# A change to a kernel

A Trainium2 kernel in raw Bass. Each change is traced through the code before it is run; then its result is given, and at the end why.

## The inputs

The reference program's inputs, by name, type and shape:

~~~text
x: float32 [2, 128, 64, 64]
L0_conv_g1: float32 [128]
L0_conv_be1: float32 [128]
L0_conv_g2: float32 [128]
L0_conv_be2: float32 [128]
L0_conv_g3: float32 [128]
L0_conv_be3: float32 [128]
L0_conv_g4: float32 [128]
L0_conv_be4: float32 [128]
L0_conv_qkv_w: float32 [384, 128]
L0_conv_qkv_b: float32 [384]
L0_conv_rpb: float32 [4, 13, 13]
L0_conv_proj_w: float32 [128, 128]
L0_conv_proj_b: float32 [128]
L0_conv_w1: float32 [128, 128]
L0_conv_bl1: float32 [128]
L0_conv_w2: float32 [128, 128]
L0_conv_bl2: float32 [128]
L0_conv_w3: float32 [128, 128]
L0_conv_bl3: float32 [128]
L1_attn_W: float32 [384, 128]
L1_attn_b: float32 [384]
L1_ffn_router_w: float32 [128, 8]
L1_ffn_router_b: float32 [8]
L1_ffn_expert_w: float32 [8, 128, 128]
L1_ffn_expert_b: float32 [8, 128]
~~~

## The kernel

This version passes the check below. Parts that the changes do not touch are left out, as marked.

~~~python
from contextlib import ExitStack
import numpy as np
import concourse.bass as bass
from concourse import mybir
F32 = mybir.dt.float32
BF16 = mybir.dt.bfloat16
ALU = mybir.AluOpType
ACT = mybir.ActivationFunctionType
AX_X = mybir.AxisListType.X
B, C, H, W = 2, 128, 64, 64
TOK = H * W
HEADS, DH, K = 4, 32, 7
GROUPS = 32
NE = 8
P = 128
R = K // 2
QR, QC = 4, 8
KR, KC = QR + 2 * R, QC + 2 * R
NK = KR * KC
PW = W + 2 * R
PADT = 4
YH = H + 2 * PADT
KH = H + 2 * R
# ... lines 24 to 26 left out
STRIPS = W // QC
# ... lines 28 to 31 left out
BLK = 512
BROWS = BLK // W
NBLK = B * TOK // BLK
T = BLK // P
FAR = -1.0e30
VEC = ["g1", "be1", "g2", "be2", "g3", "be3", "g4", "be4", "bq", "bk", "bv", "bp", "bl1", "bl3", "lbq", "lbk"]
# ... lines 38 to 50 left out
def build(nc, x, kept, prep, rows, rpb, laT, expw, rw, rb, expb, out):
    ctx = ExitStack()
    with ctx:
# ... lines 54 to 56 left out
        def ps(stack, name, shape=(P, 512), dt=F32):
            return stack.enter_context(nc.psum_tensor(name, list(shape), dt))
# ... lines 59 to 66 left out
        WP, ident, groupavg, center, causal = (keep[:, len(VEC) + k * P:len(VEC) + (k + 1) * P] for k in range(5))
# ... lines 68 to 78 left out
        Y = sb(ctx, "Y", [P, B, YH, PW])
# ... lines 80 to 88 left out
        with ExitStack() as mem:
# ... lines 90 to 149 left out
            def _(sp):
# ... lines 151 to 162 left out
                for cc, c0 in enumerate((0, QC, W - QC)):
                    for qc in range(QC):
                        start = min(max(c0 + qc - R, 0), W - K)
                        at, idx = start - (c0 - R), start - (c0 + qc) + K - 1
# ... lines 167 to 169 left out
                for rc, r0 in enumerate((0, QR, H - QR)):
                    for qr in range(QR):
                        start = min(max(r0 + qr - R, 0), H - K)
                        at, idx = start - (r0 - R), start - (r0 + qr) + K - 1
# ... lines 174 to 180 left out
            def _(pool):
# ... lines 182 to 185 left out
                for b in range(B):
                    nc.gpsimd.memset(Y[:, b, 0:PADT, :], 0.0).then_inc(pads_set, 1)
                    nc.gpsimd.memset(Y[:, b, PADT + H:YH, :], 0.0).then_inc(pads_set, 1)
                    nc.gpsimd.memset(Y[:, b, PADT:PADT + H, 0:R], 0.0).then_inc(pads_set, 1)
                    nc.gpsimd.memset(Y[:, b, PADT:PADT + H, R + W:PW], 0.0).then_inc(pads_set, 1)
                    nc.gpsimd.memset(KEY[:, b, 0:R, :], 0.0).then_inc(pads_set, 1)
                    nc.gpsimd.memset(KEY[:, b, R + H:KH, :], 0.0).then_inc(pads_set, 1)
                    nc.gpsimd.memset(KEY[:, b, R:R + H, 0:R], 0.0).then_inc(pads_set, 1)
                    nc.gpsimd.memset(KEY[:, b, R:R + H, R + W:PW], 0.0).then_inc(pads_set, 1)
# ... lines 195 to 217 left out
            def _(act):
# ... lines 219 to 229 left out
                def normalise(i, par, d):
                    j, b = shift(i, par + d)
                    if exists(j):
                        m = B * j + b
                        wait(act, r_turned, m - 1)
                        nc.scalar.activation(rslot[:, b, :], X[:, b, bass.ds(j * BLK, BLK)], ACT.Identity,
# ... lines 236 to 246 left out
                def store_y(i, par):
                    j, b = shift(i, par - 3)
                    if exists(j):
                        m = B * j + b
                        wait(act, y_turned, m + 1)
                        nc.scalar.activation(Y[:, b, bass.ds(j * BROWS + PADT, BROWS), R:R + W],
                                             TB[b][:].rearrange("p (r c) -> p r c", c=W), ACT.Copy).then_inc(y_stored, 1)
                def store_k(i, par):
                    j, b = shift(i, par - 4)
                    if exists(j):
                        m = B * j + b
                        wait(act, k_made, m + 1)
                        nc.scalar.activation(KEY[:, b, bass.ds(j * BROWS + R, BROWS), R:R + W],
                                             KP[b][:].rearrange("p (r c) -> p r c", c=W), ACT.Identity,
# ... lines 261 to 274 left out
            def _(dve):
# ... lines 276 to 336 left out
                def stats(i, par):
                    j, b = shift(i, par)
                    if exists(j):
                        m = B * j + b
                        wait(dve, r_turned, m + 1)
                        wait(dve, y_mv, T * (m - 1))
                        for t in range(T):
                            nc.vector.bn_stats(tstat[:, b, t, :], TA[par][:, t * P:(t + 1) * P]).then_inc(y_stats, 1)
                        wait(dve, y_ready, T // 2 * (m - 1))
                        wait(dve, y_nb, m - 1)
                        wait(dve, y_stats, T * (m + 1))
                        settle(dve, passed["dve"])
                        for t in range(T):
                            nc.vector.bn_aggr(tmv[:, b, t, :], tstat[:, b, t, :]).then_inc(y_mv, 1)
                        wait(dve, y_mv, T * m + T)
                        wait(dve, y_rstd, m - 1)
                        nc.vector.tensor_scalar_add(tve[:, b, :], tmv[:, b, :, 1], 1e-5).then_inc(y_ve, 1)
# ... lines 354 to 366 left out
                def steps(i):
                    for par in range(4):
                        apply(i, par)
                        stats(i, par)
# ... lines 371 to 374 left out
            def _(pe):
                mm = nc.tensor.matmul
# ... lines 377 to 379 left out
                mm(wq_be, wqkv_in[:, 0, :], v("be1"), start=True, stop=True)
                mm(wk_be, wqkv_in[:, 1, :], v("be1"), start=True, stop=True)
                mm(wv_be, wqkv_in[:, 2, :], v("be1"), start=True, stop=True)
                mm(w1_be, w123_in[:, 0, :], v("be2"), start=True, stop=True)
                mm(w3_be, w123_in[:, 2, :], v("be4"), start=True, stop=True).then_inc(prep_cols, 1)
                pe.wait_ge(w_scaled, 2)
                mm(w1c_ps, center, w1g[:], start=True, stop=True)
                mm(w3c_ps, center, w3g[:], start=True, stop=True).then_inc(prep_mat, 1)
                pe.wait_ge(cols_done, 5)
                mm(wp_bv, WP, bvc[:], start=True, stop=True).then_inc(prep_bv, 1)
                pe.wait_ge(w1c_done, 2)
                mm(wpz_ps, wp_in, w1c[:], start=True, stop=True).then_inc(prep_mat, 1)
                pe.wait_ge(bpc_done, 1)
                rp = row_ps.rearrange("p (k c) -> p k c", k=3)
                mm(rp[:, 0, :], bvc[:], WP, start=True, stop=True)
                mm(rp[:, 1, :], bpc[:], w1c[:], start=True, stop=True)
                mm(rp[:, 2, :], v("be3"), w123_in[:, 1, :], start=True, stop=True).then_inc(prep_rows, 1)
                pe.wait_ge(gn_mom, 2)
                pe.wait_ge(rows_done, 3)
                mm(gsum, groupavg, mom[:].rearrange("p b s -> p (b s)"), start=True, stop=True).then_inc(gn_avg, 1)
# ... lines 400 to 402 left out
                def turn_r(i, par):
                    j, b = shift(i, par)
                    if exists(j):
# ... lines 406 to 409 left out
                        for t in range(T):
                            ins = nc.tensor.transpose(TA[par][:, t * P:(t + 1) * P], rslot[:, b, t * P:(t + 1) * P], ident)
                        ins.then_inc(r_turned, 1)
                def turn_y(i, par):
                    j, b = shift(i, par - 2)
                    if exists(j):
# ... lines 416 to 419 left out
                        for t in range(T):
                            ins = nc.tensor.transpose(TB[b][:, t * P:(t + 1) * P], yn[:, b, t * P:(t + 1) * P], ident)
                        ins.then_inc(y_turned, 1)
                def keys(i, par):
                    j, b = shift(i, par - 4)
                    if exists(j):
# ... lines 426 to 428 left out
                        mm(KP[b][:], WK[:], Y[:, b, bass.ds(j * BROWS + PADT, BROWS), R:R + W],
# ... lines 430 to 436 left out
        with ExitStack() as mem:
# ... lines 438 to 440 left out
            S = sb(mem, "S", [P, 2, 2, NK])
# ... lines 442 to 475 left out
            def _(pool):
                nc.gpsimd.memset(FR[:], 0.0).then_inc(frames_zero, 1)
                def table(i, par, d, rc):
                    s, b, m = strip_at(i, par, d)
                    if exists(s):
# ... lines 481 to 483 left out
                        nc.gpsimd.tensor_copy(tcur[:, b, rc:rc + 1, :], tab[:, bass.ds(cls, 1), rc, :]).then_inc(table_ready, 1)
# ... lines 485 to 504 left out
            def _(dve):
                def strip(i, par, d):
                    s, b, m = strip_at(i, par, d)
                    if exists(s):
                        wait(dve, qv_made, 4 * (m - 1))
                        nc.vector.tensor_copy(ystrip[:, b], Y[:, b, :, bass.ds(s * QC, KC)]).then_inc(strip_ready, 1)
# ... lines 511 to 555 left out
            def _(act):
# ... lines 557 to 581 left out
                def store_attn(i, par, d):
                    s, b, m = strip_at(i, par, d)
                    if exists(s):
                        wait(act, pv_done, PAIRS * (m + 1))
                        wait(act, strip_ready, m + 3 if not isinstance(m, int) else min(m + 3, NSTRIP))
                        nc.scalar.activation(Y[:, b, PADT:PADT + H, bass.ds(s * QC + R, QC)],
# ... lines 588 to 604 left out
            def _(pe):
                mm = nc.tensor.matmul
                def queries(i, par, d):
                    s, b, m = strip_at(i, par, d)
                    if exists(s):
                        wait(pe, strip_ready, m + 1)
                        wait(pe, v_ready, 3 * m)
                        mm(QV[0][:], WQ[:], ystrip[:, b, PADT:PADT + H, R:R + QC], start=True, stop=True).then_inc(qv_made, 1)
                def values(i, par, d, group):
                    s, b, m = strip_at(i, par, d)
                    if exists(s):
# ... lines 616 to 619 left out
                        for c in range(VG):
                            ch = VG * group + c
                            ins = mm(QV[VBANK[group]][0:CHK, c * P:(c + 1) * P],
# ... lines 623 to 625 left out
                def scores(i, par, p, d):
                    s, b, m, pp, g = pair_at(i, par, p, d)
                    if exists(s):
                        wait(pe, q_ready, HEADS * (m + 1))
                        wait(pe, scored, 2 * (g - 1))
                        for t in range(2):
                            tile = 2 * pp + t
                            ins = mm(SP[pp % 2][:, t * NK:(t + 1) * NK],
                                     Q[:, b, tile].rearrange("p h q -> p (h q)"),
                                     KEY[:, b, QR * tile:QR * tile + KR, bass.ds(s * QC, KC)], start=True, stop=True)
                        ins.then_inc(s_made, 1)
                def turn(i, par, p, d):
                    s, b, m, pp, g = pair_at(i, par, p, d)
                    if exists(s):
                        wait(pe, normed, g + 1)
                        wait(pe, pt_ready, g - 1)
                        for c in range(2):
                            for t in range(2):
                                at = (2 * c + t) * P
                                ins = nc.tensor.transpose(PP[pp % 2][0:CHK, at:at + P],
                                                          FR[:, pp % 2, (2 * t + c) * CHK:(2 * t + c + 1) * CHK], ident)
                        ins.then_inc(p_turned, 1)
                def weigh(i, par, p, d):
                    s, b, m, pp, g = pair_at(i, par, p, d)
                    if exists(s):
# ... lines 651 to 654 left out
                        for h in range(HEADS):
                            hs = slice(h * DH, (h + 1) * DH)
                            for c in range(2):
                                ins = mm(OP[b][hs, 2 * NQ * pp:2 * NQ * (pp + 1)], V[:, b, pp + c, hs],
                                         PT[:, pp % 2, c, :, hs], start=c == 0, stop=c == 1, tile_position=(0, h * DH))
                        ins.then_inc(pv_done, 1)
                def steps(i):
                    for par in range(2):
                        for p in range(PAIRS):
                            turn(i, par, p, 0)
# ... lines 665 to 678 left out
        with ExitStack() as mem:
            per = {}
            def counter(name, n=1):
                s = sem(name)
                per[name] = (s, n)
                return s
            def done(eng, name, m, n=None):
                s, each = per[name]
                m = min(m, NBLK - 1) if isinstance(m, int) else m
                wait(eng, s, each * m + (each if n is None else n))
            LW = sb(mem, "LW", [P, 3, P])
            EW = sb(mem, "EW", [P, NE * P])
            RW = sb(mem, "RW", [P, NE])
            RB = sb(mem, "RB", [P, NE])
            EBX = sb(mem, "EBX", [T * NE, T, P])
            rank = sb(mem, "rank", [P, T, NE])
# ... lines 695 to 699 left out
            aslot = two("aslot")
            rslot2, xslot, rT, xn, xnT, u, uT, x1b = (
                one(n) for n in ("rslot2", "xslot", "rT", "xn", "xnT", "u", "uT", "x1b"))
            x1, t0, t1 = two("x1"), two("t0"), two("t1")
            tn, tnT, eq, ek, rq, rk, qf, kf, kt, am = (
                one(n) for n in ("tn", "tnT", "eq", "ek", "rq", "rk", "qf", "kf", "kt", "am"))
# ... lines 706 to 708 left out
            td, osum = one("td"), one("osum")
# ... lines 710 to 713 left out
            gate = two("gate", (T, NE))
            gateT = sb(mem, "gateT", [T * NE, B, P])
            lg, is1, w1_, first, lg2, is2, w2_, second, ga, gb = (
                two(n, (T, NE)) for n in ("lg", "is1", "wt1", "first", "lg2", "is2", "wt2", "second", "ga", "gb"))
            top1, best1, top2, best2, gap, e2, dn, g1, g2 = (
                two(n, (T,)) for n in ("top1", "best1", "top2", "best2", "gap", "e2", "dn", "gt1", "gt2"))
            NORMS = {2: "p", 3: "x1", 4: "u", 5: "t0", 6: "t1"}
# ... lines 721 to 728 left out
            M = [ps(mem, f"M{i}") for i in range(2)]
# ... lines 730 to 733 left out
            for name, n in dict(a_copied=1, r_made=1, x_made=1, rt_made=1, rT_ready=1, z1_made=1, xt_made=1, x1_ready=T, x1b_ready=1,
                                xn_ready=T, xn_turned=1, xnT_ready=1, z2_made=1, u_ready=1, u_turned=1, uT_ready=1,
                                z3_made=1, t0_ready=T, p_made=1, tn_ready=T, tn_turned=1, tnT_ready=1, q_made=1,
                                k_made3=1, v_made=1, e_ready=4, v_stored=1, f_ready=2, k_turned=1, kt_ready=1,
                                a_made=1, a_masked=1, num_made=T, state_made=T, state_ready=T, den_ready=2, rden_ready=1,
                                t1_ready=T, td_ready=T, td_turned=1, tdT_ready=1, logits_made=1, gated=1, e2_ready=1,
                                gate_steps=18, g_turned=1, gT_ready=1, eb_made=1, moe_made=2 * T, prods=4 * T, sums=2 * T,
                                chain=4 * T, base_ready=1, osum_ready=1, o_turned=1, oT_ready=1).items():
                counter(name, n)
            for k in NORMS:
                counter(f"stats{k}", T)
# ... lines 745 to 749 left out
            inc = lambda ins, name: ins.then_inc(per[name][0], 1)
            tile = lambda t: slice(t * P, (t + 1) * P)
            NPAIR = NBLK // B
            LAG = dict(pre=0, a=1, b=2, e=3, c=4, g=5, d=6, h=7, o=8)
# ... lines 754 to 766 left out
            def _(sp):
# ... lines 768 to 770 left out
                sp.dma_start(RB[:], rb.broadcast_to([P, NE])).then_inc(lw_in, 16)
                sp.wait_ge(ebx_zero, 1)
                for t in range(T):
                    sp.dma_start(EBX[t * NE:(t + 1) * NE, t, :], expb).then_inc(ebx_in, 16)
                def steps(i):
                    for par in range(2):
                        if s := stream(i, par, "o"):
                            j, b, m = s
                            done(sp, "oT_ready", m)
                            sp.dma_start(out[b][:, bass.ds(j * BLK, BLK)], oT[:, b, :]).then_inc(stored[b], 16)
# ... lines 781 to 784 left out
            def _(pool):
                tt = nc.gpsimd.tensor_tensor
                nc.gpsimd.memset(EBX[:], 0.0).then_inc(ebx_zero, 1)
# ... lines 788 to 792 left out
                for e in range(NE):
                    nc.gpsimd.memset(rank[:, :, e:e + 1], float(NE - e)).then_inc(preset, 1)
# ... lines 795 to 810 left out
                def sums(s, t):
                    if s:
# ... lines 813 to 816 left out
                        done(pool, "osum_ready", m - 2)
                        inc(tt(psum4[:, b, tile(t)], half[:, t % 2, 0, :], half[:, t % 2, 1, :], ALU.add), "sums")
                def steps(i):
                    for par in range(2):
                        pre, a, b_, e, c, g, d, h, o = (stream(i, par, n) for n in LAG)
                        rstd(3, b_, "xn_ready")
# ... lines 823 to 828 left out
                        rstd(2, a, "x1_ready")
                        if b_:
                            j, b, m = b_
                            done(pool, "xt_made", m - 1)
                            inc(tt(xslot[:, b, :], X[:, b, bass.ds(j * BLK, BLK)], b3[:].broadcast_to([P, BLK]), ALU.add),
                                "x_made")
                        sums(h, 3)
                        if h:
                            j, b, m = h
                            done(pool, "chain", m)
                            done(pool, "sums", m)
                            done(pool, "o_turned", m - 1)
                            inc(tt(osum[:, b, :], acc[:, b, :], psum4[:, b, :], ALU.add), "osum_ready")
# ... lines 842 to 844 left out
            def _(act):
                copy = lambda dst, src: nc.scalar.activation(dst, src, ACT.Copy)
# ... lines 847 to 853 left out
                                                     bias=nb[k][:, b, t:t + 1], scale=rs[k][:, b, t:t + 1]), name)
                def evacuate(s, dst, src, made, name, reader, depth=1):
                    if s:
                        j, b, m = s
                        done(act, made, m)
                        done(act, reader, m - depth)
                        inc(copy(dst[:, b, :], src[:]), name)
                def experts(s, t):
                    if s:
                        j, b, m = s
                        done(act, "gated", m)
                        done(act, "moe_made", m, 2 * t + 1)
                        if t >= 2:
                            done(act, "sums", m, 2 * (t - 2) + 1)
                        else:
                            done(act, "sums", m - 1, 2 * (t + 2) + 1)
                        for e in range(4):
                            inc(nc.scalar.activation(prod[:, t % 2, e, :], M[0][:, tile(e)], ACT.Copy,
                                                     scale=gate[:, b, t, e:e + 1]), "prods")
                def features(s, n, bank, made, bias, e, r):
                    if s:
                        j, b, m = s
                        bias = vec[:, VI[bias]:VI[bias] + 1]
                        done(act, made, m)
                        done(act, "f_ready", m - 1)
                        inc(nc.scalar.activation(e[:, b, :], bank[:], ACT.Exp, bias=bias), "e_ready")
                        inc(nc.scalar.activation(r[:, b, :], bank[:], ACT.Relu, bias=bias), "e_ready")
                def running(s, tiles):
                    if s:
                        j, b, m = s
                        for t in tiles:
                            done(act, "state_made", m, t + 1)
                            done(act, "num_made", m, t)
                            inc(copy(state[:, b, (t + 1) % 2, :], SPS[:, b * (P + 1):(b + 1) * (P + 1)]), "state_ready")
                def steps(i):
                    for par in range(2):
# ... lines 890 to 906 stand in the diff
                            done(act, "u_turned", m - 1)
                            done(act, "stats4", m - 1)
                            inc(nc.scalar.activation(u[:, b, :], G[2][:], ACT.Relu), "u_ready")
                        running(g, (2, 3))
                        experts(h, 0)
                        evacuate(e, uT, G[2], "u_turned", "uT_ready", "z3_made")
                        evacuate(c, tnT, G[0], "tn_turned", "tnT_ready", "v_made")
                        apply(3, b_, xn, x1, "xn_ready", "xn_turned")
                        experts(h, 1)
                        features(c, 0, G[0], "q_made", "lbq", eq, rq)
                        evacuate(d, tdT, G[3], "td_turned", "tdT_ready", "moe_made", depth=2)
                        features(c, 1, G[1], "k_made3", "lbk", ek, rk)
                        apply(6, g, td, t1, "td_ready", "td_turned")
                        experts(h, 2)
                        if c:
                            j, b, m = c
# ... lines 923 to 930 stand in the diff
                            done(act, "gate_steps", m, 13)
                            done(act, "gated", m - 2)
                            inc(nc.scalar.activation(e2[:, b, :], gap[:, b, :], ACT.Exp), "e2_ready")
                act.wait_ge(preset, 5)
                over_blocks(act, steps)
            @block.vector
            def _(dve):
                tt, stt, ts = nc.vector.tensor_tensor, nc.vector.scalar_tensor_tensor, nc.vector.tensor_scalar
                def stats(k, s, src, made, between=lambda: None):
                    if s:
                        j, b, m = s
                        done(dve, made, m)
                        done(dve, f"mv{k}", m - 2)
                        for t in range(T):
                            inc(nc.vector.bn_stats(bn[k][:, b, t, :], src(b, t)), f"stats{k}")
                            between()
                        done(dve, f"nb{k}" if k in nb else f"rs{k}", m - 2)
                        done(dve, f"stats{k}", m)
                        settle(dve, passed["dve"])
                        for t in range(T):
                            inc(nc.vector.bn_aggr(mvs[k][:, b, t, :], bn[k][:, b, t, :]), f"mv{k}")
                def experts(s, t, between=lambda: None):
                    if s:
                        j, b, m = s
                        done(dve, "moe_made", m, 2 * t + 2)
                        done(dve, "gated", m)
                        done(dve, "base_ready", m)
                        done(dve, "osum_ready", m - 2)
                    for e in range(4):
                        if s:
                            if e:
                                done(dve, "chain", m, 4 * t + e)
                            inc(stt(acc[:, b, tile(t)], M[1][:, tile(e)], gate[:, b, t, 4 + e:5 + e],
                                    (acc if e else base)[:, b, tile(t)], ALU.mult, ALU.add), "chain")
                        between()
                def gating(s, n):
# ... lines 967 to 969 left out
                    wide = lambda v: v[:, b, :].unsqueeze(2).broadcast_to([P, T, NE])
# ... lines 971 to 980 left out
                    if n == 0:
                        done(dve, "logits_made", m)
                        done(dve, "gated", m - 2)
                        done(dve, "e2_ready", m - 2)
                        ins = tt(lg[:, b], G[3][:, 0:T * NE].rearrange("p (t e) -> p t e", t=T),
                                 RB[:].unsqueeze(1).broadcast_to([P, T, NE]), ALU.add)
                    else:
                        done(dve, "gate_steps", m, n)
                    if 1 <= n <= 5:
                        ins = pick(n - 1, lg, top1, is1, w1_, best1, first)
                    elif n == 6:
                        ins = stt(lg2[:, b], first[:, b], -3.0e38, lg[:, b], ALU.mult, ALU.add)
                    elif 7 <= n <= 11:
                        ins = pick(n - 7, lg2, top2, is2, w2_, best2, second)
                    elif n == 12:
                        ins = tt(gap[:, b, :], top2[:, b, :], top1[:, b, :], ALU.subtract)
                    elif n == 13:
                        done(dve, "e2_ready", m)
                        ins = nc.vector.tensor_scalar_add(dn[:, b, :], e2[:, b, :], 1.0)
                    elif n == 14:
                        ins = nc.vector.reciprocal(g1[:, b, :], dn[:, b, :])
                    elif n == 15:
                        ins = tt(g2[:, b, :], g1[:, b, :], e2[:, b, :], ALU.mult)
                    elif n == 16:
                        ins = tt(ga[:, b], first[:, b], wide(g1), ALU.mult)
                    elif n == 17:
                        ins = tt(gb[:, b], second[:, b], wide(g2), ALU.mult)
                    elif n == 18:
                        done(dve, "prods", m - 2)
                        done(dve, "g_turned", m - 2)
                        done(dve, "chain", m - 2)
                        inc(tt(gate[:, b], ga[:, b], gb[:, b], ALU.add), "gated")
                        return
                    inc(ins, "gate_steps")
                LATE = 13
                def features(s, n, e, r, f):
                    if s:
                        j, b, m = s
                        done(dve, "e_ready", m, 2 * n + 2)
                        done(dve, "a_made", m - 1)
                        done(dve, "num_made", m - 1)
                        inc(stt(f[:, b, :], e[:, b, :], 1.0, r[:, b, :], ALU.min, ALU.add), "f_ready")
# ... lines 1023 to 1030 stand in the diff
                            done(dve, "z1_made", m)
# ... lines 1032 to 1052 stand in the diff
                            done(dve, "rden_ready", m - 2)
                            for n, bank in enumerate((G[3], G[4])):
                                inc(nc.vector.tensor_scalar_add(
                                    den[:, b, 2 * n:2 * n + 2],
                                    bank[:, 0:2 * (P + 1)].rearrange("p (t n) -> p t n", t=2)[:, :, P], 1e-6), "den_ready")
                            done(dve, "den_ready", m)
                            done(dve, "t1_ready", m - 2)
                            inc(nc.vector.reciprocal(rden[:, b, :], den[:, b, :]), "rden_ready")
                            done(dve, "rden_ready", m)
                            done(dve, "base_ready", m - 2)
                            done(dve, "td_ready", m - 2)
                            for t in range(T):
                                bank, at = (G[3], G[4])[t // 2], (t % 2) * (P + 1)
                                inc(stt(t1[:, b, tile(t)], bank[:, at:at + P], rden[:, b, t:t + 1], t0[:, b, tile(t)],
                                        ALU.mult, ALU.add), "t1_ready")
                        experts(h, 0)
                        stats(6, g, lambda b, t: t1[:, b, tile(t)], "t1_ready")
                        if e:
                            j, b, m = e
                            done(dve, "xt_made", m)
                            done(dve, "t0_ready", m - 1)
                            inc(tt(x1b[:, b, :], x1[:, b, :], G[1][:], ALU.add), "x1b_ready")
                            done(dve, "z3_made", m)
                            done(dve, "rs4", m)
                            done(dve, "x1b_ready", m)
                            done(dve, "t1_ready", m - 2)
                            for t in range(T):
                                inc(stt(t0[:, b, tile(t)], G[2][:, tile(t)], rs[4][:, b, t:t + 1], x1b[:, b, tile(t)],
                                        ALU.mult, ALU.add), "t0_ready")
                        experts(h, 1)
                        stats(5, e, lambda b, t: t0[:, b, tile(t)], "t0_ready")
                        features(c, 0, eq, rq, qf)
                        features(c, 1, ek, rk, kf)
                        n = 0
                        def gate_step():
                            nonlocal n
                            if n < LATE:
                                gating(d, n)
                                n += 1
                        experts(h, 2, gate_step)
# ... lines 1093 to 1106 stand in the diff
                            done(dve, "num_made", m - 1)
# ... lines 1108 to 1113 stand in the diff
                dve.wait_ge(lw_in, 64)
                dve.wait_ge(preset, 5 + NE)
                over_blocks(dve, steps)
            @block.tensor
            def _(pe):
                mm, turn = nc.tensor.matmul, nc.tensor.transpose
                def bias(bank, name):
                    mm(bank[:].rearrange("p (t n) -> p t n", t=T), ones3[:],
                       bias3[:, BIAS.index(name)].unsqueeze(1).broadcast_to([96, T, P]), start=True, stop=False,
                       skip_group_check=True)
                def linear(bank, src, b, w, last=True):
                    for t in range(T):
                        ins = mm(bank[:, tile(t)], src[:, b, tile(t)], w, start=False, stop=True, skip_group_check=True)
                    return ins
                def turned(s, bank, src, ready, released, name):
                    if s:
                        j, b, m = s
                        done(pe, ready, m)
                        released(m)
                        for t in range(T):
                            ins = turn(bank[:, tile(t)], src[:, b, tile(t)], ident)
                        inc(ins, name)
                def experts(s, t):
                    if s:
                        j, b, m = s
                        done(pe, "tdT_ready", m)
                        done(pe, "prods", m, 4 * t)
                        inc(mm(M[0][:], tdT[:, b, tile(t)], EW[:, 0:BLK], start=True, stop=True), "moe_made")
                        done(pe, "chain", m, 4 * t)
                        done(pe, "base_ready", m)
                        inc(mm(M[1][:], tdT[:, b, tile(t)], EW[:, BLK:], start=True, stop=True), "moe_made")
                def num(s, tiles):
                    if s:
                        j, b, m = s
                        mine = slice(b * (P + 1), (b + 1) * (P + 1))
                        for t in tiles:
                            out = (G[3], G[4])[t // 2][:, (t % 2) * (P + 1):(t % 2 + 1) * (P + 1)]
                            mm(out, am[:, b, tile(t)], va[:, b, t, :], start=True, stop=False)
                            if t:
                                done(pe, "state_ready", m, t)
                            else:
                                done(pe, "state_ready", m - 1)
                            inc(mm(SPS[:, mine], kt[:, b, tile(t)], va[:, b, t, :], start=False, stop=True,
                                   skip_group_check=True), "state_made")
                            inc(mm(out, qf[:, b, tile(t)], state[:, b, t % 2, :], start=False, stop=True), "num_made")
                def steps(i):
                    for par in range(2):
# ... lines 1161 to 1178 stand in the diff
                            done(pe, "a_masked", m)
                            done(pe, "v_stored", m)
                            done(pe, "gate_steps", m - 2, 1)
# ... lines 1182 to 1195 stand in the diff
                        experts(h, 0)
                        turned(e, G[2], u, "u_ready", lambda m: None, "u_turned")
                        turned(c, G[0], tn, "tn_ready", lambda m: done(pe, "rT_ready", m + 2), "tn_turned")
                        turned(e, G[1], xslot, "x_made", lambda m: done(pe, "x1_ready", m + 1), "xt_made")
                        if e:
                            j, b, m = e
                            done(pe, "uT_ready", m)
                            for t in range(T):
                                ins = mm(G[2][:, tile(t)], uT[:, b, tile(t)], W3[:], start=True, stop=True)
                            inc(ins, "z3_made")
                        experts(h, 1)
                        if c:
                            j, b, m = c
                            done(pe, "tnT_ready", m)
                            inc(mm(G[0][:], LW[:, 0, :], tnT[:, b, :], start=True, stop=True), "q_made")
                        turned(d, G[3], td, "td_ready", lambda m: done(pe, "t1_ready", m + 1), "td_turned")
                        if c:
                            j, b, m = c
                            done(pe, "x1b_ready", m + 1)
                            inc(mm(G[1][:], LW[:, 1, :], tnT[:, b, :], start=True, stop=True), "k_made3")
                        experts(h, 2)
                        if d:
                            j, b, m = d
                            done(pe, "tdT_ready", m)
                            for t in range(T):
                                ins = mm(G[3][:, t * NE:(t + 1) * NE], tdT[:, b, tile(t)], RW[:], start=True, stop=True)
                            inc(ins, "logits_made")
                        if c:
                            j, b, m = c
                            done(pe, "t1_ready", m - 1)
                            bias(G[4], "v")
                            inc(linear(G[4], tnT, b, LW[:, 2, :]), "v_made")
                        if a:
# ... lines 1229 to 1243 stand in the diff
                mm(SPS[:, 0:B * (P + 1)], ones3[:], zero3[:], start=True, stop=True).then_inc(state_zero, 1)
                pe.wait_ge(state_zero, 1)
                over_blocks(pe, steps)
def constants():
    eye = np.eye(P, dtype=np.float32)
    group = np.kron(np.eye(GROUPS), np.full((C // GROUPS, C // GROUPS), GROUPS / C)).astype(np.float32)
    center = (np.eye(P) - np.full((P, P), 1.0 / P)).astype(np.float32)
    causal = np.triu(np.ones((P, P), np.float32))
    return np.concatenate([eye, group, center, causal], axis=1)
def kernel(**inputs):
    import concourse.bacc as bacc
    from concourse.bass_utils import run_bass_kernel_spmd as run
    g = {k: np.asarray(v) for k, v in inputs.items()}
    L0, L1 = "L0_conv_", "L1_"
    qkvb, lab = g[L0 + "qkv_b"], g[L1 + "attn_b"]
    col = {**{n: g[L0 + n] for n in ("g1", "be1", "g2", "be2", "g3", "be3", "g4", "be4", "bl1", "bl3")},
           "bq": qkvb[0:C], "bk": qkvb[C:2 * C], "bv": qkvb[2 * C:], "bp": g[L0 + "proj_b"],
           "lbq": lab[0:C], "lbk": lab[C:2 * C]}
    side = lambda ws: np.stack([w.T for w in ws], axis=1)
    arrays = {
        "x": g["x"].reshape(B, C, TOK),
        "kept": np.concatenate([np.stack([col[n] for n in VEC], axis=1), g[L0 + "proj_w"].T, constants()], axis=1),
        "prep": side(np.split(g[L0 + "qkv_w"], 3) + [g[L0 + "w1"], g[L0 + "w2"], g[L0 + "w3"], g[L0 + "proj_w"].T]),
        "rows": np.stack([g[L0 + "proj_b"], g[L0 + "bl2"], lab[2 * C:]])[None],
        "rpb": g[L0 + "rpb"],
        "laT": side(np.split(g[L1 + "attn_W"], 3)),
        "expw": g[L1 + "ffn_expert_w"].transpose(1, 0, 2).reshape(C, NE * C),
        "rw": g[L1 + "ffn_router_w"],
        "rb": g[L1 + "ffn_router_b"].reshape(1, NE),
        "expb": g[L1 + "ffn_expert_b"],
    }
    arrays = {k: np.ascontiguousarray(v) for k, v in arrays.items()}
    nc = bacc.Bacc("TRN2", target_bir_lowering=False, num_devices=1)
    args = {k: nc.dram_tensor("in_" + k, v.shape, mybir.dt.from_np(v.dtype), kind="ExternalInput").ap()
            for k, v in arrays.items()}
# ... lines 1279 to 1281 left out
    return r.results[0]["out"].reshape(B, C, H, W)
~~~

## The check

Each version is built for the chip and then run in the instruction-level simulator with its race detector on. The run must end, and the outputs must be finite and agree with the reference within bounds. A version can fail by a data race, a semaphore race, a deadlock, NaN or inf, wrong values, a read of memory that it has not written, or a refusal by the build. The simulator fills memory that was never written with NaN and refuses most reads of bytes that still belong to an earlier tile.

## Change 1, to the kernel above

~~~diff
--- before.py
+++ after.py
@@ -890,17 +890,17 @@
                         pre, a, b_, e, c, g, d, h, o = (stream(i, par, n) for n in LAG)
                         evacuate(b_, rT, G[0], "rt_made", "rT_ready", "x1_ready")
                         evacuate(e, xnT, G[2], "xn_turned", "xnT_ready", "z2_made")
+                        running(g, (0, 1))
+                        if h:
+                            j, b, m = h
+                            done(act, "g_turned", m)
+                            done(act, "eb_made", m - 2)
+                            inc(copy(gateT[:, b, :], M[1][0:T * NE, 0:P]), "gT_ready")
                         if o:
                             j, b, m = o
                             done(act, "o_turned", m)
                             wait(act, stored[b], 16 * j)
                             inc(copy(oT[:, b, :], G[4][:]), "oT_ready")
-                        if h:
-                            j, b, m = h
-                            done(act, "g_turned", m)
-                            done(act, "eb_made", m - 2)
-                            inc(copy(gateT[:, b, :], M[1][0:T * NE, 0:P]), "gT_ready")
-                        running(g, (0, 1))
                         if e:
                             j, b, m = e
                             done(act, "z2_made", m)
@@ -923,8 +923,8 @@
                             done(act, "v_made", m)
                             done(act, "num_made", m - 2)
                             inc(copy(va[:, b, :, 0:P], G[4][:].rearrange("p (t n) -> p t n", t=T)), "v_stored")
+                        evacuate(c, kt, G[0], "k_turned", "kt_ready", "state_made")
                         experts(h, 3)
-                        evacuate(c, kt, G[0], "k_turned", "kt_ready", "state_made")
                         apply(5, e, tn, t0, "tn_ready", "tn_turned")
                         if d:
                             j, b, m = d
@@ -1023,8 +1023,10 @@
                 def steps(i):
                     for par in range(2):
                         pre, a, b_, e, c, g, d, h, o = (stream(i, par, n) for n in LAG)
-                        for n in range(LATE, per["gate_steps"][1] + 1):
-                            gating(h, n)
+                        late = list(range(LATE, per["gate_steps"][1] + 1))
+                        def late_gate_step():
+                            if late:
+                                gating(h, late.pop(0))
                         if b_:
                             j, b, m = b_
                             done(dve, "rT_ready", m)
@@ -1032,21 +1034,30 @@
                             done(dve, "rs2", m)
                             done(dve, "xn_ready", m - 2)
                             done(dve, "x1b_ready", m - 2)
-                            for t in range(T):
+                        for t in range(T):
+                            if b_:
                                 inc(stt(x1[:, b, tile(t)], G[1][:, tile(t)], rs[2][:, b, t:t + 1], rT[:, b, tile(t)],
                                         ALU.mult, ALU.add), "x1_ready")
-                        stats(3, b_, lambda b, t: x1[:, b, tile(t)], "x1_ready")
+                            late_gate_step()
+                        stats(3, b_, lambda b, t: x1[:, b, tile(t)], "x1_ready", late_gate_step)
+                        while late:
+                            late_gate_step()
                         if a:
                             j, b, m = a
                             done(dve, "rt_made", m - 1)
                             inc(ts(rslot2[:, b, :], X[:, b, bass.ds(j * BLK, BLK)], gn_scale[:, b:b + 1],
                                    res_bias[:, b:b + 1], ALU.mult, ALU.add), "r_made")
-                        stats(4, e, lambda b, t: u[:, b, tile(t)], "u_ready")
+                        if pre:
+                            j, b, m = pre
+                            done(dve, "z1_made", m - 2)
+                            inc(nc.vector.tensor_copy(aslot[:, b, :].rearrange("p (r c) -> p r c", c=W),
+                                                      Y[:, b, bass.ds(j * BROWS + PADT, BROWS), R:R + W]), "a_copied")
                         if h:
                             j, b, m = h
                             done(dve, "eb_made", m)
                             done(dve, "chain", m - 2)
                             inc(tt(base[:, b, :], t1[:, b, :], M[1][:], ALU.add), "base_ready")
+                        stats(4, e, lambda b, t: u[:, b, tile(t)], "u_ready")
                         if g:
                             j, b, m = g
                             done(dve, "num_made", m)
@@ -1093,14 +1104,6 @@
                         stats(2, a, lambda b, t: G[2][:, tile(t)], "p_made", gate_step)
                         while n < 8:
                             gate_step()
-                        experts(h, 3, gate_step)
-                        gate_step()
-                        if pre:
-                            j, b, m = pre
-                            done(dve, "z1_made", m - 2)
-                            inc(nc.vector.tensor_copy(aslot[:, b, :].rearrange("p (r c) -> p r c", c=W),
-                                                      Y[:, b, bass.ds(j * BROWS + PADT, BROWS), R:R + W]), "a_copied")
-                        gate_step()
                         if c:
                             j, b, m = c
                             done(dve, "a_made", m)
@@ -1108,6 +1111,9 @@
                             inc(tt(am[:, b, :].rearrange("p (t n) -> p t n", t=T),
                                    G[1][:].rearrange("p (t n) -> p t n", t=T),
                                    causal.unsqueeze(1).broadcast_to([P, T, P]), ALU.mult), "a_masked")
+                        experts(h, 3, gate_step)
+                        gate_step()
+                        gate_step()
                         gate_step()
                         while n < LATE:
                             gate_step()
@@ -1161,18 +1167,12 @@
                         pre, a, b_, e, c, g, d, h, o = (stream(i, par, n) for n in LAG)
                         turned(b_, G[0], rslot2, "r_made", lambda m: done(pe, "kt_ready", m - 3), "rt_made")
                         turned(e, G[2], xn, "xn_ready", lambda m: done(pe, "stats2", m + 1), "xn_turned")
-                        turned(o, G[4], osum, "osum_ready", lambda m: done(pe, "v_stored", m + 3), "o_turned")
                         if b_:
                             j, b, m = b_
                             done(pe, "a_copied", m)
                             done(pe, "a_masked", m - 3)
                             bias(G[1], "z1")
                             inc(linear(G[1], aslot, b, WPZ[:]), "z1_made")
-                        if h:
-                            j, b, m = h
-                            done(pe, "gated", m)
-                            done(pe, "chain", m - 1)
-                            inc(turn(M[1][0:T * NE, 0:P], gate[:, b].rearrange("p t e -> p (t e)"), ident), "g_turned")
                         if g:
                             j, b, m = g
                             done(pe, "kt_ready", m)
@@ -1182,14 +1182,20 @@
                         num(g, (0, 1))
                         if h:
                             j, b, m = h
-                            done(pe, "gT_ready", m)
-                            inc(mm(M[1][:], gateT[:, b, :], EBX[:].rearrange("p t n -> p (t n)"), start=True, stop=True),
-                                "eb_made")
+                            done(pe, "gated", m)
+                            done(pe, "chain", m - 1)
+                            inc(turn(M[1][0:T * NE, 0:P], gate[:, b].rearrange("p t e -> p (t e)"), ident), "g_turned")
+                        turned(o, G[4], osum, "osum_ready", lambda m: done(pe, "v_stored", m + 3), "o_turned")
                         if e:
                             j, b, m = e
                             done(pe, "xnT_ready", m)
                             bias(G[2], "z2")
                             inc(linear(G[2], xnT, b, W2[:]), "z2_made")
+                        if h:
+                            j, b, m = h
+                            done(pe, "gT_ready", m)
+                            inc(mm(M[1][:], gateT[:, b, :], EBX[:].rearrange("p t n -> p (t n)"), start=True, stop=True),
+                                "eb_made")
                         if g:
                             done(pe, "oT_ready", g[2] - 3)
                         num(g, (2, 3))
@@ -1229,15 +1235,16 @@
                             j, b, m = a
                             done(pe, "a_copied", m)
                             done(pe, "t0_ready", m - 2)
+                            done(pe, "stats2", m - 1)
                             bias(G[2], "p")
                             inc(linear(G[2], aslot, b, WP), "p_made")
-                        experts(h, 3)
                         turned(c, G[0], kf, "f_ready", lambda m: None, "k_turned")
                         if c:
                             j, b, m = c
                             for t in range(T):
                                 ins = mm(G[1][:, tile(t)], kf[:, b, tile(t)], qf[:, b, tile(t)], start=True, stop=True)
                             inc(ins, "a_made")
+                        experts(h, 3)
                 pe.wait_ge(lw_in, 64)
                 pe.wait_ge(ebx_in, 64)
                 pe.wait_ge(preset, 5)
~~~

### Trace

1. Hunks in order.
- ACT 890: order becomes `running(g,(0,1))`, gateT copy (M[1]), oT copy (G[4]).
- ACT 923: `evacuate` of kt (G[0]) moves before `experts(h,3)`.
- DVE 1023: late gate steps 13 to 18 become `late_gate_step`.
- DVE 1032: late steps interleave with x1 and `stats(3)`; the aslot copy (`a_copied`) moves up from the end of the step; `base` moves before `stats(4)`.
- DVE 1093 and 1108: `a_masked` (G[1] to am) moves before `experts(h,3)`.
- PE 1161 and 1182: order becomes xn turn, z1, `num(0,1)`, g turn (M[1]), o turn (G[4]), z2, eb, `num(2,3)`.
- PE 1229: adds a wait on `stats2`; `experts(h,3)` moves behind the k turn (G[0]) and `a_made` (G[1]).

2. Indices. `stream` is left out. The printed waits fix it: `kt_ready, m - 3` for b_ (lag 2) names c (lag 4) one step earlier. With a step s = 2i+par, a stream has m = s − lag. So pre=s, a=s−1, b_=s−2, e=s−3, c=s−4, g=s−5, d=s−6, h=s−7, o=s−8, with m in 0..15. The moved wait `v_stored, m + 3` for o gives s−5, which is c of step s−1, and agrees.

3. Loop variables on DVE. The `stt` into x1 now alternates with `gating(h, ...)`. Does gating overwrite `b` or `m` of `steps`? It is a separate function whose unpacking is local, and `late_gate_step` binds neither. `inc` reads no `m`. The `stats` lambda takes its own `b`. `late` holds 13..18, six entries; the x1 loop pops four, then `stats` pops two, or the `while` does when b_ is empty (s = 18 onward). All six are issued each step, the same count as before.

4. Same-engine read-after-write. Each late step waits `done(dve, "gate_steps", m, n)`, and `stats` waits `x1_ready` fully before `bn_stats`. No semaphore of these chains was removed.

5. aslot. The DVE copy for m=s writes `aslot[:, b]`, a `two` buffer with b = m mod 2. Readers of the previous content (m−2) are `p_made` (stream a, step s−1) and `z1_made` (stream b_, step s). The wait is `done(dve, "z1_made", m - 2)`, z1 of step s. Is that reachable earlier in the step? DVE already waits `z1_made` for the b_ block of step s at the top. `p_made` of m−2 precedes z1 on PE, and the Trainium skill page "TensorE: Matmul & The Clock Gate" states that matmuls start and end in program order; DVE `stats(2)` also waited on it in step s−1. At s=0 and 1 there is no earlier content; at s=15, z1 of m=13 is awaited. The overwrite is ordered.

6. G[2] and the new wait. Users per step: xn turn, xnT copy, z2, u Relu, u turn, uT copy, z3, t0, p, `stats2`. Before p, `done(pe, "t0_ready", m - 2)` names e of step s. For s=1,2 there is no e, so p of m=1 at s=2 follows `stats2` of m=0 with no xn turn between. In the old code `a_copied` m=1 sat after `stats(2)` of step 1 on DVE and covered it. The moved copy drops that cover, and the added `done(pe, "stats2", m - 1)` restores it by a direct wait. For s≥3 the xn turn waits `stats2, m + 1` = s−2, the same count, so it adds no cycle.

7. Anything else that `a_copied` covered? PE waits it at z1 for m=s−2 and at p for m=s−1. It now marks the early part of step s−1. G[1] before z1: `a_masked, m - 3` exists from s=5. For s=3, z1 of m=1 overwrites G[1] read by x1 of m=0 at step 2. The p of step 2 waits `a_copied` m=1 and, in the new code, `stats2` m=0, both issued on DVE in step 1, so the cover lies elsewhere: the xn turn at s=3 (e, m=0) waits `stats2` m=1, issued on DVE in step 2 after `stats(3)` had waited `x1_ready` m=0. At s=4, G[1] was last read by x1b (e, m=0, step 3); the xn turn waits `stats2` m=2, issued after `done(dve, "x1b_ready", m)`. Both orders hold.

8. Deadlock trace, first half of a middle step.
- PE rt turn needs `r_made` and `kt_ready` from step s−1; ACT rT follows.
- PE xn turn, then ACT xnT. PE z1 needs `a_masked` of step s−1.
- DVE x1 needs `rT_ready`, `z1_made`, `rs2` (pool, from `stats2` of step s−1). Step 13 needs `e2_ready`, last on ACT in step s−1. Step 18 needs counts for m−2.
- PE `num(0,1)` t=1 waits `state_ready`; ACT `running(0,1)` now comes directly after xnT. PE reaches the g turn only after it, so the old ACT order would have cycled; the new one matches.
- g turn waits `gated` (DVE, independent of later PE work) and `chain` m−1; ACT gateT follows.
- o turn waits `osum_ready` from pool in step s−1; ACT oT follows. z2, eb, then `num(2,3)` after `oT_ready, g[2] - 3` = s−8.
- DVE `base` needs `eb_made`, which is ahead of `num(2,3)` and waits on no DVE work behind `base`. `stats(4)` needs ACT u, from z2. Every wait points backwards.

9. Second half. PE: `experts(h,2)`, logits, v, p, k turn, `a_made`, `experts(h,3)`. ACT: `experts(h,2)`, va, kt, `experts(h,3)`. kt waits `k_turned` and `state_made` m−1 = g of step s, both earlier on PE. PE `experts(h,3)` needs `prods` 12 and `chain` 12, from the third expert round on ACT and DVE. DVE: `experts(h,2)`, `stats(2)`, gate steps to 8, `a_masked`, `experts(h,3)`. `a_made` needs `f_ready`, issued before DVE `experts(h,2)`. Pool `sums` waits are partly left out; ACT's `experts(h,3)` waits sums of t=1, which predate it. No cycle appears.

10. Banks for the advanced k turn and `a_made`. G[0] was last read by ACT features 0 and G[1] by features 1; `f_ready` 2 follows `e_ready` 4. The move past `experts(h,3)` removes only waits on `prods` and `chain`, which concern M[0] and M[1]. At the next step the rt turn waits `kt_ready` and z1 waits `a_masked`. The `am` overwrite waits `num_made, m - 1`, and kt waits `state_made`.

11. G[4] for the o turn: prior reader is the va copy, covered by `v_stored`; in tail steps 20 to 23 the count clamps to 15, and the t1 read or previous oT read must be covered. At s=21, t1 of m=15 (step 20) is covered by `td_turned` in step 21 only after the o turn, but `gated` h and `chain` m−1 = h of step 20 follow t1 on DVE, and the g turn now precedes the o turn. At s=22 and 23, oT of the previous step precedes ACT `prods`, awaited by PE `experts` in that step. The new order only adds waits ahead of the o turn.

12. M[1]: g turn after `chain` m−1, eb after `gT_ready`, `base` after `eb_made`, expert matmul after `base_ready`. The chain is intact. G[3] for `num(0,1)` waits `gate_steps, m - 2, 1`, unchanged. It now precedes the `gated` wait; the t1 read of step s−1 is covered by the `t1_ready` waits ahead of v and of the td turn.

13. PSUM flags. z1 and z2 groups stay contiguous on their banks; SPS is untouched. No new buffer, operand or space.

14. Weighing. No certain fault was found. The riskiest new access is p writing G[2] at s=2 against `stats(2)` of m=0, closed by `done(pe, "stats2", m - 1)`. A residual risk is an edge-step race or a cycle through omitted pool lines. The version is expected to pass.

Verdict before the run: it passes the check (chance of passing: 80 in 100).

### Result

The version passed the check.

## Why change 1 passed

A near version failed with a data race:

~~~text
PsumBankConflict: PSUM bank conflict (core 0): DVE READ(G2) and the earlier PE WRITE(G2) both use PSUM bank 2, partitions 0-31, and nothing orders them: the earlier instruction is PE instruction #2128 and engine DVE is only synchronized with PE instructions through #2115.
Prior Instruction I-9205 :  PE Matmult out=[dt.float32@G2_set+256:[[512, 128], [1, 128]]] in=[dt.float32@keep_set+16:[[656, 128], [1, 128]], dt.float32@aslot_set+768:[[1024, 128], [1, 128]]] start_tensor_calc=False stop_tensor_calc=True tile_size=(128, 128) tile_position=(0, 0) 
[cut]
~~~

From that version to this one:

~~~diff
--- before.py
+++ after.py
@@ -1236,4 +1236,5 @@
                             done(pe, "a_copied", m)
                             done(pe, "t0_ready", m - 2)
+                            done(pe, "stats2", m - 1)
                             bias(G[2], "p")
                             inc(linear(G[2], aslot, b, WP), "p_made")
~~~

The weak place is G[2], which PE writes for `p_made` and DVE reads in `stats(2, a, ...)`. The change moves the `aslot` copy from the end of the DVE step to its early part. In the passing kernel that copy stood after `stats(2)`, so PE's `done(pe, "a_copied", m)` also ordered p of block m behind the `bn_stats` reads of block m − 1. After the move it no longer does. From m = 2 on, the xn turn waits `stats2, m + 1` earlier in the same step. For m = 1 there is no e stream yet, so neither that turn nor `t0_ready, m - 2` covers it. The added `done(pe, "stats2", m - 1)` closes the gap.

The near version lacks only this line. Its message names a PE Matmult from `aslot_set` and `keep_set` into `G2_set`, which is `linear(G[2], aslot, b, WP)`. The `aslot_set+768` offset falls in slot 1 of a 1024-element row, so this is likely p of m = 1 against `stats(2)` of m = 0.

The deciding rule is in the message and in the Trainium skill page "PSUM — Partial Sum Buffer". Two engines on one bank and quadrant without a semaphore collide when their accesses overlap in time, and the read can return wrong data. Behaviour on the chip: not run.

The trace in hindsight. Step 6 decided it: it found the cover that `a_copied` had given and the wait that replaces it. The near run confirms it.



Step 11 is false in "covered by `td_turned` in step 21 only after the o turn". d = s − 6 is m=14 at step 20, whose turn waits `t1_ready, m + 1` = 15 before the o turn of step 21. Step 11 also starts the clamp one step early: at s=20 the count `m + 3` is 15 by itself and names the va copy of step 19, so the clamp acts only in steps 21 to 23.

Step 2 inferred the left-out `stream`; steps 8 and 9 rested on left-out pool lines. The pass settles step 14's doubts in the simulator only.

To carry over. When an instruction that increments a semaphore moves earlier in its engine's stream, list what the waits on that semaphore covered only through its old position. Check the first trips, where later pipeline stages and their waits do not exist yet.
